# A change to a kernel

A Trainium2 kernel in Tile for eight cores. Each change is traced through the code before it is run; then its result is given, and at the end why.

## The inputs

From the reference program:

~~~python
kernel_name = 'mk_decoder_preln_d1_seqx_r4_4fdc66'
~~~

The reference program's inputs, by name, type and shape, before any split over the cores:

~~~text
x: bfloat16 [16, 256, 256]
ctx_1024: bfloat16 [16, 77, 256]
L0_attn_W: bfloat16 [256, 768]
L0_xattn_Wq: bfloat16 [256, 256]
L0_xattn_bq: bfloat16 [256]
L0_xattn_Wk: bfloat16 [256, 256]
L0_xattn_bk: bfloat16 [256]
L0_xattn_Wv: bfloat16 [256, 256]
L0_xattn_bv: bfloat16 [256]
L0_ffn_Wfc_s: bfloat16 [256, 1024]
L0_ffn_bfc_s: bfloat16 [1024]
L0_ffn_Wproj_s: bfloat16 [1024, 256]
L0_ffn_bproj_s: bfloat16 [256]
L0_ffn_Wr: bfloat16 [256, 8]
L0_ffn_Wfc: bfloat16 [8, 256, 1024]
L0_ffn_bfc: bfloat16 [8, 1024]
L0_ffn_Wproj: bfloat16 [8, 1024, 256]
L0_ffn_bproj: bfloat16 [8, 256]
~~~

## The kernel

This version passes the check below.

~~~python
import concourse.bass as bass
import concourse.tile as tile
from concourse import mybir
from concourse.libnrt import PhysicalAddress, get_dma_mask_from_physical
from concourse.masks import make_identity
from concourse.replica_groups import logical_to_physical_core_id
F32 = mybir.dt.float32
BF = mybir.dt.bfloat16
U32 = mybir.dt.uint32
I32 = mybir.dt.int32
ACT = mybir.ActivationFunctionType
ALU = mybir.AluOpType
AX = mybir.AxisListType
ET = mybir.EngineType
P = 128
NE = 8
NH = 8
def input_shard_spec():
    core = ("core_a", "core_b", "hbm")
    return {"x": (core, None, None), "ctx_1024": (core, None, None)}
ALT = {k: True for k in ("norm10", "norm11", "norm20", "norm21", "norm30", "norm31", "kT0", "kT1", "x10", "x11", "x20", "x21",
                          "evac100", "evac101", "evac110", "evac111", "evac200", "evac201", "evac210", "evac211",
                          "evac300", "evac301", "evac310", "evac311")}
ORDER = []
FILL = 24.0
CAP = 128
class Plan:
    @staticmethod
    def hop(a, b):
        if a == b:
            return 0.0 if a == "pe" else 0.13
        return 0.19 if "pe" in (a, b) else 0.145
    def __init__(self, bank_pools):
        self.steps, self.avail, self.banks = [], {}, bank_pools
        self.filler = None
    def ready(self, key, t):
        self.avail[key] = t
    def psum(self, name, shape, dt=F32, banks=None):
        return {"name": name, "shape": shape, "dt": dt, "banks": banks}
    def step(self, eng, cost, fn, r=(), w=(), pr=0.0):
        pr = ORDER[len(self.steps)] if len(self.steps) < len(ORDER) else pr
        self.steps.append({"e": eng, "c": cost, "fn": fn, "r": r, "w": w, "pr": pr})
    def emit(self):
        key = lambda k: ("psum", k["name"]) if isinstance(k, dict) else k
        last_w, readers, nbanks = {}, {}, len(self.banks)
        tiles, users = {}, {}
        for i, s in enumerate(self.steps):
            deps = set()
            s["t0"] = 0.0
            for k in s["r"]:
                k = key(k)
                assert k in last_w or k in self.avail, k
                deps.add(last_w.get(k))
                s["t0"] = max(s["t0"], self.avail.get(k, 0.0))
            for k in s["w"]:
                k = key(k)
                deps.add(last_w.get(k))
                deps.update(readers.get(k, ()))
            for k in s["r"]:
                readers.setdefault(key(k), []).append(i)
            for k in s["w"]:
                last_w[key(k)], readers[key(k)] = i, []
            s["deps"] = deps - {None, i}
            s["ps"] = [k for k in (*s["r"], *s["w"]) if isinstance(k, dict)]
            for k in s["ps"]:
                tiles[k["name"]] = k
                users.setdefault(k["name"], set()).add(i)
        tail = [0.0] * len(self.steps)
        for i in reversed(range(len(self.steps))):
            s = self.steps[i]
            tail[i] += s["c"]
            for d in s["deps"]:
                tail[d] = max(tail[d], tail[i] + self.hop(self.steps[d]["e"], s["e"]))
        end, start, free = {}, {}, {}
        bank_of, bank_free, left = {}, [0.0] * nbanks, {n: set(u) for n, u in users.items()}
        todo = set(range(len(self.steps)))
        while todo:
            cand = []
            for i in todo:
                s = self.steps[i]
                if not all(d in end for d in s["deps"]):
                    continue
                t = max(s["t0"], free.get(s["e"], 0.0))
                for d in s["deps"]:
                    t = max(t, end[d] + self.hop(self.steps[d]["e"], s["e"]))
                ok = True
                for k in s["ps"]:
                    if k["name"] not in bank_of:
                        av = [bank_free[b] for b in (k["banks"] or range(nbanks)) if bank_free[b] is not None]
                        ok = ok and bool(av)
                        t = max(t, min(av, default=0.0))
                if ok:
                    cand.append((t, i))
            assert cand, (bank_of, bank_free, [(self.steps[i]["e"], self.steps[i]["w"], self.steps[i]["ps"]) for i in todo if all(d in end for d in self.steps[i]["deps"])])
            t0, i0 = min(cand)
            e0 = self.steps[i0]["e"]
            t, i = min(((t, i) for t, i in cand if self.steps[i]["e"] == e0 and t <= t0 + 0.12),
                       key=lambda c: (self.steps[c[1]]["pr"], -tail[c[1]], c[1]))
            s = self.steps[i]
            for k in s["ps"]:
                if k["name"] not in bank_of:
                    b = min((b for b in (k["banks"] or range(nbanks)) if bank_free[b] is not None and bank_free[b] <= t),
                            key=lambda b: -bank_free[b])
                    bank_of[k["name"]], bank_free[b] = b, None
            start[i], end[i] = t, t + s["c"]
            free[s["e"]] = end[i]
            todo.remove(i)
            for k in s["ps"]:
                left[k["name"]].discard(i)
                if not left[k["name"]]:
                    left[k["name"]] = {-1}
                    bank_free[bank_of[k["name"]]] = max(end[u] for u in users[k["name"]]) + 0.19
        made = {}
        order = [(start[i], i, None) for i in start]
        if self.filler:
            pe = sorted((start[i], end[i]) for i in start if self.steps[i]["e"] == "pe")
            for (_, t), (u, _) in zip(pe, pe[1:]):
                if u - t > 0.2 and u < self.filler[1]:
                    order.append((t + 1e-6, -1, int((u - t) * 0.8 / 0.056)))
        for _, i, n in sorted(order, key=lambda o: o[0]):
            if i < 0:
                self.filler[0](n)
                continue
            s = self.steps[i]
            for k in s["ps"]:
                if k["name"] not in made:
                    made[k["name"]] = k["t"] = self.banks[bank_of[k["name"]]].tile(k["shape"], k["dt"], tag="b", name=k["name"])
            s["fn"]()
        return start, end
def kernel(tc, ins, outs):
    nc = tc.nc
    out = outs[0]
    with (
        tc.sbuf_pool(name="const", bufs=1) as cp,
        tc.sbuf_pool(name="work", bufs=1) as wp,
        tc.psum_pool(name="pb0", bufs=1) as pb0,
        tc.psum_pool(name="pb1", bufs=1) as pb1,
        tc.psum_pool(name="pb2", bufs=1) as pb2,
        tc.psum_pool(name="pb3", bufs=1) as pb3,
        tc.psum_pool(name="pb4", bufs=1) as pb4,
        tc.psum_pool(name="pb5", bufs=1) as pb5,
        tc.psum_pool(name="pacc", bufs=1) as pacc,
    ):
        pl = Plan([pb0, pb1, pb2, pb3, pb4, pb5])
        step, psum = pl.step, pl.psum
        mm, tr = nc.tensor.matmul, nc.tensor.transpose
        act, vec, pool = nc.scalar, nc.vector, nc.gpsimd
        def sb(name, shape, dt=F32):
            return wp.tile(shape, dt, name=name)
        x_sb = cp.tile([P, 2, 2, 256], BF, name="x_sb")
        wqkv = cp.tile([P, 2, 768], BF, name="wqkv")
        ctx = cp.tile([77, 2, 256], BF, name="ctx")
        wx = cp.tile([P, 3, 2, 256], BF, name="wx")
        nc.sync.dma_start(out=x_sb[:, 0], in_=ins["x"][0].rearrange("(p j) d -> p j d", j=2))
        nc.scalar.dma_start(out=wqkv[:], in_=ins["L0_attn_W"].rearrange("(c p) f -> p c f", p=P))
        nc.sync.dma_start(out=x_sb[:, 1], in_=ins["x"][1].rearrange("(p j) d -> p j d", j=2))
        nc.sync.dma_start(out=ctx[:], in_=ins["ctx_1024"].rearrange("b s d -> s b d"))
        for i, n in ((1, "L0_xattn_Wk"), (0, "L0_xattn_Wq"), (2, "L0_xattn_Wv")):
            nc.sync.dma_start(out=wx[:, i], in_=ins[n].rearrange("(c p) f -> p c f", p=P))
        nc.scalar.preload_act_table_set("natural_log_exp_and_others")
        zeros = cp.tile([P, 512], BF, name="zeros")
        nc.vector.memset(zeros[:], 0.0)
        eps = cp.tile([P, 1], F32, name="eps")
        nc.vector.memset(eps[:], 1e-5)
        ident = cp.tile([P, P], BF, name="ident")
        make_identity(nc, ident[:])
        ve = cp.tile([77, 2, 257], BF, name="ve")
        nc.vector.memset(ve[:, :, 256:257], 1.0)
        vv = wp.tile([P, 2, 2, 257], BF, name="vv")
        nc.vector.memset(vv[:, :, :, 256:257], 1.0)
        ones = cp.tile([P, P], BF, name="ones")
        nc.vector.memset(ones[:], 1.0)
        ones1 = ones[0:1, :]
        brow = cp.tile([76, P], BF, name="brow")
        nc.gpsimd.dma_start(out=brow[72:74, :], in_=ins["L0_xattn_bq"].rearrange("(t p) -> t p", p=P))
        nc.gpsimd.dma_start(out=brow[74:76, :], in_=ins["L0_xattn_bk"].rearrange("(t p) -> t p", p=P))
        nc.gpsimd.dma_start(out=brow[0:8, :], in_=ins["L0_ffn_bfc_s"].rearrange("(t p) -> t p", p=P))
        nc.gpsimd.dma_start(out=brow[8:72, :], in_=ins["L0_ffn_bfc"].rearrange("e (t p) -> (e t) p", p=P))
        bv = cp.tile([1, 256], BF, name="bv")
        nc.gpsimd.dma_start(out=bv[:], in_=ins["L0_xattn_bv"][None, :])
        wr = cp.tile([P, 2, NE], BF, name="wr")
        nc.gpsimd.dma_start(out=wr[:], in_=ins["L0_ffn_Wr"].rearrange("(c p) f -> p c f", p=P))
        b2 = cp.tile([NE, 256], BF, name="b2")
        nc.gpsimd.dma_start(out=b2[:], in_=ins["L0_ffn_bproj"][:, :])
        b2s = cp.tile([1, 2, 256], BF, name="b2s")
        for j in range(2):
            nc.gpsimd.dma_start(out=b2s[:, j], in_=ins["L0_ffn_bproj_s"][None, :])
        mhalf = cp.tile([P, 2], F32, name="mhalf")
        nc.gpsimd.memset(mhalf[:], -0.5)
        utri = cp.tile([P, P], BF, name="utri")
        nc.gpsimd.memset(utri[:], 1.0)
        nc.gpsimd.affine_select(out=utri[:], in_=utri[:], compare_op=ALU.is_gt, fill=0.0, base=0,
                                pattern=[[1, P]], channel_multiplier=-1)
        iob = cp.tile([P, 256], BF, name="iob")
        nc.gpsimd.iota(iob[:], pattern=[[1, 256]], base=0, channel_multiplier=0,
                       allow_small_or_imprecise_dtypes=True)
        iob1 = cp.tile([P, P], BF, name="iob1")
        nc.gpsimd.iota(iob1[:], pattern=[[1, P]], base=1, channel_multiplier=0,
                       allow_small_or_imprecise_dtypes=True)
        pos = cp.tile([P, 2], F32, name="pos")
        nc.gpsimd.iota(pos[:], pattern=[[P, 2]], base=0, channel_multiplier=1,
                       allow_small_or_imprecise_dtypes=True)
        info = cp.tile([P, 2, 2, NE, 2], BF, name="info")
        for b in range(2):
            nc.gpsimd.tensor_copy(info[:, b, :, :, 0], pos[:].unsqueeze(2).to_broadcast([P, 2, NE]))
        hts = [wp.tile([P, NH, P], BF, name=f"ht{i}") for i in range(3)]
        for i in range(3):
            nc.gpsimd.memset(hts[i][:], 0.0)
        w1 = [cp.tile([P, 2, 1024], BF, name=f"w1_{e}") for e in range(NE + 1)]
        w2 = [cp.tile([P, NH, 256], BF, name=f"w2_{e}") for e in range(NE + 1)]
        for e in range(NE + 1):
            s1 = ins["L0_ffn_Wfc_s"] if e == 0 else ins["L0_ffn_Wfc"][e - 1]
            s2 = ins["L0_ffn_Wproj_s"] if e == 0 else ins["L0_ffn_Wproj"][e - 1]
            nc.sync.dma_start(out=w1[e][:], in_=s1.rearrange("(c p) f -> p c f", p=P))
            nc.sync.dma_start(out=w2[e][:], in_=s2.rearrange("(t p) f -> p t f", p=P))
        for k, t in ((("x", 0), 2.35), (("x", 1), 4.6), ("wqkv", 3.9), ("ctx", 5.0), ("wk", 5.4), ("wq", 5.8), ("wv", 6.2),
                     ("brow", 7.2), ("bv", 10.4), ("wr", 13.6), ("b2", 15.2), ("b2s", 18.4), ("const", 9.5), ("ident", 2.9), ("expset", 2.3)):
            pl.ready(k, t)
        for e in range(NE + 1):
            pl.ready(("w1", e), 7.2 + 3.18 * e)
            pl.ready(("w2", e), 8.8 + 3.18 * e)
        xn = wp.tile([P, 2, 2, 256], BF, name="xn")
        xnT = [wp.tile([P, 2, 256], BF, name=f"xnT{b}") for b in range(2)]
        qT = [wp.tile([P, 2, 256], BF, name=f"qT{b}") for b in range(2)]
        kk = wp.tile([P, 2, 2, 256], BF, name="kk")
        kv = wp.tile([P, 2, 2, 257], BF, name="kv")
        x1 = wp.tile([P, 2, 2, 256], F32, name="x1")
        x2 = [wp.tile([P, 2, 256], F32, name=f"x2{b}") for b in range(2)]
        x2n = wp.tile([P, 2, 2, 256], BF, name="x2n")
        x2T = [wp.tile([P, 2, 256], BF, name=f"x2T{b}") for b in range(2)]
        x3n = [wp.tile([P, 2, 256], BF, name=f"x3n{b}") for b in range(2)]
        x3T = [wp.tile([P, 2, 256], BF, name=f"x3T{b}") for b in range(2)]
        yo = [wp.tile([P, 2, 256], BF, name=f"yo{b}") for b in range(2)]
        COLD, WARM = 1 / 1.9e3, 1 / 1.95e3
        def layernorm(n, b, src, skey, dst, dstT, pr, bf_src=False):
            st = sb(f"st{n}{b}", [P, 2, 6])
            mv = sb(f"mv{n}{b}", [P, 2, 2])
            rs = sb(f"rs{n}{b}", [P, 2])
            nm = sb(f"nm{n}{b}", [P, 1])
            for j in range(2):
                step("dve", 0.335, lambda j=j: vec.bn_stats(st[:, j], src[:, j]), [(*skey, j)], [("st", n, b, j)], pr)
            for j in range(2):
                step("dve", 0.075, lambda j=j: vec.bn_aggr(mv[:, j], st[:, j]), [("st", n, b, j)], [("mv", n, b, j)], pr)
            def rstd():
                act.activation(rs[:], mv[:, :, 1], ACT.Ln, bias=eps[:])
                act.activation(rs[:], rs[:], ACT.Exp, scale=-0.5)
            step("act", 0.36, rstd, [("mv", n, b, 0), ("mv", n, b, 1), "expset"], [("rs", n, b)], pr)
            step("dve", 0.23 if bf_src else 0.323,
                 lambda: vec.tensor_scalar(dst[:, 0], src[:, 0], mv[:, 0, 0:1], rs[:, 0:1], ALU.subtract, ALU.mult),
                 [("rs", n, b), ("mv", n, b, 0), (*skey, 0)], [("n", n, b, 0)], pr)
            if ALT[f"norm{n}{b}"]:
                step("dve", 0.07, lambda: vec.scalar_tensor_tensor(nm[:], mv[:, 1, 0:1], -1.0, rs[:, 1:2], ALU.mult, ALU.mult),
                     [("rs", n, b), ("mv", n, b, 1)], [("nm", n, b)], pr)
                step("act", 0.49, lambda: act.activation(dst[:, 1], src[:, 1], ACT.Identity, bias=nm[:], scale=rs[:, 1:2]),
                     [("rs", n, b), ("nm", n, b), (*skey, 1)], [("n", n, b, 1)], pr)
            else:
                step("act", 0.0, lambda: None, [("rs", n, b)], [("nm", n, b)], pr)
                step("dve", 0.23 if bf_src else 0.323,
                     lambda: vec.tensor_scalar(dst[:, 1], src[:, 1], mv[:, 1, 0:1], rs[:, 1:2], ALU.subtract, ALU.mult),
                     [("rs", n, b), ("mv", n, b, 1), (*skey, 1)], [("n", n, b, 1)], pr)
            for j in range(2):
                t = psum(f"lt{n}{b}{j}", [P, 2, P], BF)
                def tp(j=j, t=t):
                    for c in range(2):
                        tr(t["t"][:, c], dst[:, j, c * P:(c + 1) * P], ident[:])
                step("pe", 256 * COLD, tp, [("n", n, b, j), "ident"], [t], pr)
                if ALT[f"evac{n}{b}{j}"]:
                    step("act", 0.264, lambda j=j, t=t: act.copy(dstT[:, :, j * P:(j + 1) * P], t["t"][:]), [t], [("nT", n, b, j)], pr)
                else:
                    step("dve", 0.198, lambda j=j, t=t: vec.tensor_copy(dstT[:, :, j * P:(j + 1) * P], t["t"][:]), [t], [("nT", n, b, j)], pr)
        def elu1(name, n, dst, ps, view, dkey, pr):
            e = sb(f"e{name}", [P, n], BF)
            m = sb(f"m{name}", [P, n], BF)
            step("act", 0.051 + n / 1.2e3, lambda: act.activation(e[:], view(), ACT.Exp), [ps, "expset"], [("e", name)], pr)
            step("dve", 0.068 + n / 3.84e3, lambda: vec.tensor_scalar_min(m[:], e[:], 1.0), [("e", name)], [("m", name)], pr)
            step("dve", 0.068 + n / 0.96e3, lambda: vec.scalar_tensor_tensor(dst, view(), 1.0, m[:], ALU.add, ALU.max),
                 [ps, ("m", name)], [dkey], pr)
        def residual(name, op, z, zkey, src, skey, dst, dkey, pr):
            step("dve", 0.396, lambda: vec.scalar_tensor_tensor(dst[:, 0], op["t"][:, 0], z[:, 0:1], src[:, 0], ALU.mult, ALU.add),
                 [op, zkey, (*skey, 0)], [(*dkey, 0)], pr)
            if ALT[name]:
                t = sb(f"t{name}", [P, 256])
                step("act", 0.36, lambda: act.mul(t[:], op["t"][:, 1], z[:, 1:2]), [op, zkey], [("t", name)], pr)
                step("pool", 0.45, lambda: pool.tensor_add(dst[:, 1], t[:], src[:, 1]), [("t", name), (*skey, 1)], [(*dkey, 1)], pr)
            else:
                step("act", 0.0, lambda: None, [zkey], [("t", name)], pr)
                step("dve", 0.396, lambda: vec.scalar_tensor_tensor(dst[:, 1], op["t"][:, 1], z[:, 1:2], src[:, 1], ALU.mult, ALU.add),
                     [op, zkey, (*skey, 1)], [(*dkey, 1)], pr)
        def attn(b, pr):
            layernorm(1, b, x_sb[:, b], ("xs", b), xn[:, b], xnT[b], pr, True)
            qp = psum(f"qp{b}", [P, 2, 256])
            def qmm():
                for dc in range(2):
                    for Dc in range(2):
                        mm(qp["t"][:, dc], wqkv[:, Dc, dc * P:(dc + 1) * P], xnT[b][:, Dc], start=Dc == 0, stop=Dc == 1)
            for j in range(2):
                kp = psum(f"kp{b}{j}", [P, 512])
                def kmm(j=j, kp=kp):
                    for Dc in range(2):
                        mm(kp["t"][:], xnT[b][:, Dc, j * P:(j + 1) * P], wqkv[:, Dc, 256:768], start=Dc == 0, stop=Dc == 1)
                step("pe", 1024 * COLD, kmm, [("nT", 1, b, j), "wqkv"], [kp], pr)
                elu1(f"k{b}{j}", 256, kk[:, b, j], kp, lambda kp=kp: kp["t"][:, 0:256], ("kk", b, j), pr)
                step("act", 0.264, lambda j=j, kp=kp: act.copy(vv[:, b, j, 0:256], kp["t"][:, 256:512]), [kp], [("vv", b, j)], pr)
            step("pe", 1024 * COLD, qmm, [("nT", 1, b, 0), ("nT", 1, b, 1), "wqkv"], [qp], pr + 0.01)
            elu1(f"q{b}", 512, qT[b][:].rearrange("p a b -> p (a b)"), qp, lambda: qp["t"][:].rearrange("p a b -> p (a b)"), ("qT", b), pr)
            for dc in range(2):
                vp = psum(f"vp{b}{dc}", [P, 257])
                def kvmm(dc=dc, vp=vp):
                    for j in range(2):
                        mm(vp["t"][:], kk[:, b, j, dc * P:(dc + 1) * P], vv[:, b, j], start=j == 0, stop=j == 1)
                step("pe", 514 * COLD, kvmm, [("kk", b, 0), ("kk", b, 1), ("vv", b, 0), ("vv", b, 1)], [vp], pr)
                step("act", 0.265, lambda dc=dc, vp=vp: act.copy(kv[:, b, dc], vp["t"][:]), [vp], [("kv", b, dc)], pr)
            op = psum(f"op{b}", [P, 2, 256])
            dp = psum(f"dp{b}", [P, 2])
            z = sb(f"z{b}", [P, 2])
            def den():
                for j in range(2):
                    for dc in range(2):
                        mm(dp["t"][:, j:j + 1], qT[b][:, dc, j * P:(j + 1) * P], kv[:, b, dc, 256:257], start=dc == 0, stop=dc == 1)
            def rz():
                vec.tensor_scalar_add(z[:], dp["t"][:], 1e-6)
                vec.reciprocal(z[:], z[:])
            step("pe", 0.25, den, [("qT", b), ("kv", b, 0), ("kv", b, 1)], [dp], pr)
            step("dve", 0.27, rz, [dp], [("z", b)], pr)
            for j in range(2):
                def num(j=j):
                    for dc in range(2):
                        mm(op["t"][:, j], qT[b][:, dc, j * P:(j + 1) * P], kv[:, b, dc, 0:256], start=dc == 0, stop=dc == 1)
                step("pe", 512 * COLD, num, [("qT", b), ("kv", b, 0), ("kv", b, 1)], [op], pr)
            residual(f"x1{b}", op, z, ("z", b), x_sb[:, b], ("xs", b), x1[:, b], ("x1", b), pr)
        for b in range(2):
            for j in range(2):
                pl.ready(("xs", b, j), 2.4 if b == 0 else 4.7)
        ctxT = cp.tile([P, 2, 2, 77], BF, name="ctxT")
        wqT = cp.tile([P, 2, 256], BF, name="wqT")
        bcol = cp.tile([P, 76], F32, name="bcol")
        bqc = cp.tile([P, 2], BF, name="bqc")
        bk16 = cp.tile([P, 2], F32, name="bk16")
        kT = cp.tile([P, 2, 154], BF, name="kT")
        mT = cp.tile([P, 2, 154], BF, name="mT")
        crow = cp.tile([1, 154], BF, name="crow")
        def context(pr):
            for b in range(2):
                t = psum(f"ct{b}", [P, 2, 78], BF)
                def tp(b=b, t=t):
                    for c in range(2):
                        tr(t["t"][:, c, 0:77], ctx[:, b, c * P:(c + 1) * P], ident[0:77, 0:77])
                step("pe", 154 * COLD, tp, ["ctx", "ident"], [t], pr)
                step("act", 0.18, lambda b=b, t=t: act.copy(ctxT[:, :, b], t["t"][:, :, 0:77]), [t], [("ctxT", b)], pr)
            t = psum("wqt", [P, 2, 2, P], BF)
            def tq():
                for dc in range(2):
                    for Dc in range(2):
                        tr(t["t"][:, dc, Dc], wx[:, 0, Dc, dc * P:(dc + 1) * P], ident[:])
            step("pe", 512 * COLD, tq, ["wq", "ident"], [t], pr)
            step("act", 0.48, lambda: act.copy(wqT[:].rearrange("p a b -> p (a b)"), t["t"][:].rearrange("p a b c -> p (a b c)")), [t], ["wqT"], pr)
            tb = psum("bt", [P, 76], BF)
            step("pe", 76 * COLD, lambda: tr(tb["t"][:], brow[:], ident[0:76, 0:76]), ["brow", "ident"], [tb], pr)
            step("act", 0.12, lambda: act.copy(bcol[:], tb["t"][:]), [tb], ["bcol"], pr)
            step("pool", 0.13, lambda: pool.tensor_copy(bqc[:], bcol[:, 72:74]), ["bcol"], ["bqc"], pr)
            step("pool", 0.13, lambda: pool.tensor_scalar_mul(bk16[:], bcol[:, 74:76], 1.0 / 16), ["bcol"], ["bk16"], pr)
            for dc in range(2):
                kp = psum(f"ktp{dc}", [P, 154])
                def kmm(dc=dc, kp=kp):
                    for Dc in range(2):
                        mm(kp["t"][:], wx[:, 1, Dc, dc * P:(dc + 1) * P], ctxT[:, Dc].rearrange("p b s -> p (b s)"), start=Dc == 0, stop=Dc == 1)
                step("pe", 308 * COLD, kmm, ["wk", ("ctxT", 0), ("ctxT", 1)], [kp], pr)
                if ALT[f"kT{dc}"]:
                    step("act", 0.28, lambda dc=dc, kp=kp: act.activation(kT[:, dc], kp["t"][:], ACT.Identity, bias=bk16[:, dc:dc + 1], scale=1.0 / 16),
                         [kp, "bk16"], [("kT", dc)], pr)
                else:
                    step("dve", 0.285, lambda dc=dc, kp=kp: vec.tensor_scalar(kT[:, dc], kp["t"][:], bcol[:, 74 + dc:75 + dc], 1.0 / 16, ALU.add, ALU.mult),
                         [kp, "bcol"], [("kT", dc)], pr)
            mp = psum("mp", [P, 2, 154])
            def mmm():
                for Dc in range(2):
                    for dc in range(2):
                        mm(mp["t"][:, Dc], wqT[:, dc, Dc * P:(Dc + 1) * P], kT[:, dc], start=dc == 0, stop=dc == 1)
            step("pe", 616 * COLD, mmm, ["wqT", ("kT", 0), ("kT", 1)], [mp], pr)
            step("act", 0.31, lambda: act.copy(mT[:], mp["t"][:]), [mp], ["mT"], pr)
            cr = psum("cr", [1, 154])
            def crm():
                for dc in range(2):
                    mm(cr["t"][:], bqc[:, dc:dc + 1], kT[:, dc], start=dc == 0, stop=dc == 1)
            step("pe", 0.4, crm, ["bqc", ("kT", 0), ("kT", 1)], [cr], pr)
            step("act", 0.18, lambda: act.copy(crow[:], cr["t"][:]), [cr], ["crow"], pr)
            for b in range(2):
                vp = psum(f"vep{b}", [77, 256])
                def vmm(b=b, vp=vp):
                    for Dc in range(2):
                        mm(vp["t"][:], ctxT[:, Dc, b], wx[:, 2, Dc], start=Dc == 0, stop=False)
                    mm(vp["t"][:], ones1[:, 0:77], bv[:], start=False, stop=True)
                step("pe", 0.86, vmm, ["wv", "bv", ("ctxT", b)], [vp], pr + 0.02)
                step("act", 0.264, lambda b=b, vp=vp: act.copy(ve[:, b, 0:256], vp["t"][:]), [vp], [("ve", b)], pr + 0.02)
        def xattn(b, pr):
            layernorm(2, b, x1[:, b], ("x1", b), x2n[:, b], x2T[b], pr)
            sp = psum(f"sp{b}", [P, 2, 77])
            mx = sb(f"mx{b}", [P, 2])
            aa = sb(f"aa{b}", [P, 2, 77], BF)
            aT = sb(f"aT{b}", [77, 2, P], BF)
            for j in range(2):
                def smm(j=j):
                    for Dc in range(2):
                        mm(sp["t"][:, j], x2T[b][:, Dc, j * P:(j + 1) * P], mT[:, Dc, b * 77:(b + 1) * 77], start=Dc == 0, stop=False)
                    mm(sp["t"][:, j], ones1, crow[:, b * 77:(b + 1) * 77], start=False, stop=True)
                step("pe", 0.41, smm, [("nT", 2, b, j), "mT", "crow"], [sp], pr)
            step("dve", 0.225, lambda: vec.tensor_reduce(mx[:], sp["t"][:], axis=AX.X, op=ALU.max, negate=True), [sp], [("mx", b)], pr)
            for j in range(2):
                step("act", 0.208, lambda j=j: act.activation(aa[:, j], sp["t"][:, j], ACT.Exp, bias=mx[:, j:j + 1]),
                     [sp, ("mx", b), "expset"], [("aa", b, j)], pr)
            t = psum(f"at{b}", [77, 2, P], BF)
            def ta(j):
                tr(t["t"][:, j], aa[:, j], ident[:])
            for j in range(2):
                step("pe", 0.2, lambda j=j: ta(j), [("aa", b, j)], [t], pr)
            step("dve", 0.198, lambda: vec.tensor_copy(aT[:], t["t"][:]), [t], [("aT", b)], pr)
            op = psum(f"xo{b}", [P, 2, 256])
            dp = psum(f"xd{b}", [P, 2])
            z = sb(f"xz{b}", [P, 2])
            def den():
                for j in range(2):
                    mm(dp["t"][:, j:j + 1], aT[:, j], ve[:, b, 256:257], start=True, stop=True)
            def num():
                for j in range(2):
                    mm(op["t"][:, j], aT[:, j], ve[:, b, 0:256], start=True, stop=True)
            step("pe", 0.2, den, [("aT", b)], [dp], pr)
            step("pe", 512 * COLD, num, [("aT", b), ("ve", b)], [op], pr)
            step("dve", 0.075, lambda: vec.reciprocal(z[:], dp["t"][:]), [dp], [("xz", b)], pr)
            residual(f"x2{b}", op, z, ("xz", b), x1[:, b], ("x1", b), x2[b], ("x2", b), pr)
        acc = [pacc.tile([P, 2, 256], F32, name=f"acc{b}") for b in range(2)]
        pm = [wp.tile([P, 2, NE, P], BF, name=f"pm{b}") for b in range(2)]
        psh, ash, dsh, rts = {}, {}, {}, {}
        cfull = sb("cfull", [1, 2, NE])
        over = sb("over", [1, 1], I32)
        rks = {}
        cnts = [sb(f"cnt{b}", [1, NE], I32) for b in range(2)]
        gTs = [wp.tile([NE, 2, P], BF, name=f"gT{b}") for b in range(2)]
        def router(b, pr):
            layernorm(3, b, x2[b], ("x2", b), x3n[b], x3T[b], pr)
            lp = psum(f"lp{b}", [P, 2, NE])
            m8 = sb(f"m8{b}", [P, 2, NE])
            i8 = sb(f"i8{b}", [P, 2, NE], U32)
            i2 = sb(f"i2{b}", [P, 2, 2], BF)
            oh = sb(f"oh{b}", [P, 2, 2, NE], BF)
            sel = sb(f"sel{b}", [P, 2, NE], BF)
            d = sb(f"d{b}", [P, 2])
            rk1 = sb(f"rk1{b}", [P, 2, NE])
            cnt = cnts[b]
            gg = sb(f"gg{b}", [P, 2, 2])
            og = sb(f"og{b}", [P, 2, 2, NE])
            gb = sb(f"gb{b}", [P, 2, NE], BF)
            def lmm(j):
                for Dc in range(2):
                    mm(lp["t"][:, j], x3T[b][:, Dc, j * P:(j + 1) * P], wr[:, Dc], start=Dc == 0, stop=Dc == 1)
            for j in range(2):
                step("pe", 0.06, lambda j=j: lmm(j), [("nT", 3, b, j), "wr"], [lp], pr)
            for j in range(2):
                step("dve", 0.14, lambda j=j: vec.max(m8[:, j], lp["t"][:, j]), [lp], [("m8", b, j)], pr)
            for j in range(2):
                step("dve", 0.14, lambda j=j: vec.max_index(i8[:, j], m8[:, j], lp["t"][:, j]), [lp, ("m8", b, j)], [("i8", b, j)], pr)
            step("dve", 0.07, lambda: vec.tensor_copy(i2[:], i8[:, :, 0:2]), [("i8", b, 0), ("i8", b, 1)], [("i2", b)], pr)
            step("dve", 0.102, lambda: vec.tensor_tensor(oh[:], iob[:, 0:NE].unsqueeze(1).unsqueeze(1).to_broadcast([P, 2, 2, NE]),
                                                         i2[:].unsqueeze(3).to_broadcast([P, 2, 2, NE]), op=ALU.is_equal),
                 [("i2", b), "const"], [("oh", b)], pr)
            step("dve", 0.08, lambda: vec.tensor_add(sel[:], oh[:, :, 0], oh[:, :, 1]), [("oh", b)], [("sel", b)], pr)
            rk = psum(f"rk{b}", [P, 3, NE])
            def rmm():
                mm(rk["t"][:, 0], utri[:], sel[:, 0], start=True, stop=True)
                mm(rk["t"][:, 1], utri[:], sel[:, 1], start=True, stop=False)
                mm(rk["t"][:, 1], ones[:], sel[:, 0], start=False, stop=True)
                mm(rk["t"][:, 2], ones[:], sel[:, 0], start=True, stop=False)
                mm(rk["t"][:, 2], ones[:], sel[:, 1], start=False, stop=True)
            step("pe", 0.15, rmm, [("sel", b), "const"], [rk], pr)
            step("dve", 0.075, lambda: vec.tensor_scalar(cnt[:], rk["t"][0:1, 2], 1.0, 128.0, ALU.max, ALU.min), [rk], [("cnt", b)], pr)
            step("dve", 0.075, lambda: vec.tensor_copy(cfull[:, b], rk["t"][0:1, 2]), [rk], [("cfull", b)], pr + 0.4)
            rks[b] = rk1
            step("dve", 0.085, lambda: vec.scalar_tensor_tensor(rk1[:], rk["t"][:, 0:2], 1.0, sel[:], ALU.add, ALU.mult), [rk, ("sel", b)], [("rk1", b)], pr)
            for e in range(NE):
                on_dve = b == 0 and e < 3
                def pmk(e=e, on_dve=on_dve):
                    for j in range(2):
                        (vec if on_dve else pool).tensor_scalar(pm[b][:, j, e], iob1[:], rk1[:, j, e:e + 1], None, ALU.is_equal)
                step("dve" if on_dve else "pool", 0.33 if on_dve else 1.15, pmk, [("rk1", b), "const"], [("pm", b, e)], pr + 0.1 + 0.01 * e)
            step("dve", 0.07, lambda: vec.tensor_sub(d[:], m8[:, :, 0], m8[:, :, 1]), [("m8", b, 0), ("m8", b, 1)], [("d", b)], pr + 0.05)
            rts[b] = (d, oh, gg, og, gb)
        def shapes(b, pr):
            cnt = cnts[b]
            def shp(et, eng, sh):
                for h in range(2):
                    _, vals = nc.values_load_multi_w_load_instructions(
                        cnt[:, 4 * h:4 * h + 4], engines=(et,), min_val=1, max_val=128,
                        skip_runtime_bounds_check_because="clamped to 1..128 by the tensor_scalar that writes them")
                    hs = [eng.shape_register(b * NE + 4 * h + i) for i in range(4)]
                    eng.move_shape(hs, [[(1, r), (P, 2)] if eng is nc.vector else [(1, r)] for r in vals])
                    for i in range(4):
                        sh[b, 4 * h + i] = hs[i]
            for k, et, eng, sh in (("pe", ET.PE, nc.tensor, psh), ("act", ET.Activation, nc.scalar, ash), ("dve", ET.DVE, nc.vector, dsh)):
                step(k, 0.4, lambda et=et, eng=eng, sh=sh: shp(et, eng, sh), [("cnt", b), "gelu"], [("sh", k, b)], pr)
        def gates(b, gp):
            d, oh, gg, og, gb = rts[b]
            step("act", 0.1, lambda: act.activation(d[:], d[:], ACT.Tanh, scale=0.5), [("d", b), "gelu"], [("ed", b)], gp)
            step("dve", 0.07, lambda: vec.tensor_scalar(gg[:, :, 0], d[:], 0.5, 0.5, ALU.mult, ALU.add), [("ed", b)], [("g0", b)], gp)
            step("dve", 0.07, lambda: vec.tensor_scalar(gg[:, :, 1], d[:], -0.5, 0.5, ALU.mult, ALU.add), [("ed", b)], [("g1", b)], gp)
            step("dve", 0.1, lambda: vec.tensor_tensor(og[:], oh[:], gg[:].unsqueeze(3).to_broadcast([P, 2, 2, NE]), op=ALU.mult),
                 [("g0", b), ("g1", b), ("oh", b)], [("og", b)], gp)
            step("dve", 0.085, lambda: vec.tensor_add(gb[:], og[:, :, 0], og[:, :, 1]), [("og", b)], [("gbv", b)], gp)
            step("dve", 0.077, lambda: vec.tensor_copy(info[:, b, :, :, 1], gb[:]), [("gbv", b), "const"], [("gb", b)], gp)
            t = psum(f"gt{b}", [NE, 2, P], BF, (0, 1))
            def tg():
                for j in range(2):
                    tr(t["t"][:, j], gb[:, j], ident[:])
            step("pe", 0.4, tg, [("gbv", b)], [t], gp + 1)
            step("dve", 0.198, lambda: vec.tensor_copy(gTs[b][:], t["t"][:]), [t], [("gT", b)], gp + 1)
        hs = [sb(f"hs{b}", [P, NH, 256], BF) for b in range(2)]
        fw1, fw2, fh = sb("fw1", [P, 2, 1024], BF), sb("fw2", [P, NH, 256], BF), sb("fh", [P, NH, 256], BF)
        def shared(b, pr):
            step("pe", 0.4, lambda: mm(acc[b][:], ones1, b2s[:], start=True, stop=False), ["b2s", "gelu"], [("acc", b)], pr)
            for hp in range(NH // 2):
                ps = psum(f"sf{b}{hp}", [P, 2, 256], F32, FC1B)
                def f1(hp=hp, ps=ps):
                    for k in range(2):
                        ht = 2 * hp + k
                        for Dc in range(2):
                            mm(ps["t"][:, k], w1[0][:, Dc, ht * P:(ht + 1) * P], x3T[b][:, Dc], start=Dc == 0, stop=Dc == 1)
                step("pe", 1024 * WARM, f1, [("nT", 3, b, 0), ("nT", 3, b, 1), ("w1", 0)], [ps], pr)
                for k in range(2):
                    ht = 2 * hp + k
                    step("act", 0.358, lambda ht=ht, k=k, ps=ps: act.activation(hs[b][:, ht], ps["t"][:, k], ACT.Gelu_apprx_tanh, bias=bcol[:, ht:ht + 1]),
                         [ps, "bcol", "gelu"], [("hs", b, ht)], pr)
            def gb2():
                for j in range(2):
                    mm(acc[b][:, j], gTs[b][:, j], b2[:], start=False, stop=False)
            step("pe", 512 * WARM, gb2, [("gT", b), "b2"], [("acc", b)], pr + 0.05)
            for ht in range(NH):
                def f2(ht=ht):
                    for j in range(2):
                        mm(acc[b][:, j], hs[b][:, ht, j * P:(j + 1) * P], w2[0][:, ht], start=False, stop=False)
                step("pe", 512 * WARM, f2, [("hs", b, ht), ("w2", 0)], [("acc", b)], pr + 0.05)
        def overflow(pr):
            step("dve", 0.1, lambda: vec.tensor_reduce(over[:], cfull[:].rearrange("p b e -> p (b e)"), axis=AX.X, op=ALU.max),
                 [("cfull", 0), ("cfull", 1)], ["over"], pr)
            def branch():
                ov = nc.values_load(over[:], min_val=0, max_val=256,
                                    skip_runtime_bounds_check_because="a count of the 256 tokens of one batch")
                with tc.If(ov > CAP):
                    gr = sb("gr", [P, 2, 2, NE])
                    gc = sb("gc", [P, 2, 2])
                    bc = sb("bc", [P, NH])
                    for b in range(2):
                        vec.scalar_tensor_tensor(gr[:, b], rks[b][:], float(CAP), rts[b][4][:], ALU.is_gt, ALU.mult)
                    with tc.For_i(0, NE, 1) as e:
                        nc.sync.dma_start(out=fw1[:], in_=ins["L0_ffn_Wfc"][bass.ds(e, 1)].rearrange("o (c p) f -> p (o c) f", p=P))
                        nc.sync.dma_start(out=fw2[:], in_=ins["L0_ffn_Wproj"][bass.ds(e, 1)].rearrange("o (t p) f -> p (o t) f", p=P))
                        vec.tensor_copy(bc[:], bcol[:, bass.ds(e * NH + NH, NH)])
                        for b in range(2):
                            vec.tensor_copy(gc[:, b], gr[:, b, :, bass.ds(e, 1)].rearrange("p j o -> p (j o)"))
                        for b in range(2):
                            for ht in range(NH):
                                ps = pb2.tile([P, 256], F32, tag="b", name="ovf")
                                for Dc in range(2):
                                    mm(ps[:], fw1[:, Dc, ht * P:(ht + 1) * P], x3T[b][:, Dc], start=Dc == 0, stop=Dc == 1)
                                act.activation(fh[:, ht], ps[:], ACT.Gelu_apprx_tanh, bias=bc[:, ht:ht + 1])
                            for j in range(2):
                                ps = pb3.tile([P, 256], F32, tag="b", name="ovy")
                                for ht in range(NH):
                                    mm(ps[:], fh[:, ht, j * P:(j + 1) * P], fw2[:, ht], start=ht == 0, stop=ht == NH - 1)
                                vec.scalar_tensor_tensor(x2[b][:, j], ps[:], gc[:, b, j:j + 1], x2[b][:, j], ALU.mult, ALU.add)
            step("pe", 0.5, branch, ["over", ("gb", 0), ("gb", 1)] + [("hs", b, ht) for b in range(2) for ht in range(NH)], ["x2f"], pr)
        R = 4
        xss = [sb(f"xs{i}", [P, 2, P], BF) for i in range(R)]
        tgs = [sb(f"tg{i}", [P, 2]) for i in range(R)]
        gs = [sb(f"g{i}", [P, 256], BF) for i in range(R)]
        yts = [sb(f"yt{i}", [P, 2, P], BF) for i in range(R)]
        yss = [sb(f"ys{i}", [P, 256], BF) for i in range(R)]
        for i in range(R):
            pool.memset(yts[i][:], 0.0)
        def unit(b, e, pr):
            u = b * NE + e
            i = u % R
            xs, tg, g, yt, ys, hT = xss[i], tgs[i], gs[i], yts[i], yss[i], hts[u % 3]
            xg = psum(f"xg{u}", [P, 258], F32, (0,))
            def gather():
                r = psh[b, e]
                for Dc in range(2):
                    for j in range(2):
                        mm(xg["t"][:, Dc * P:(Dc + 1) * P].shape_from_register(r), x3n[b][:, j, Dc * P:(Dc + 1) * P],
                           pm[b][:, j, e].shape_from_register(r), start=j == 0, stop=j == 1)
                for j in range(2):
                    mm(xg["t"][:, 256:258], pm[b][:, j, e], info[:, b, j, e], start=j == 0, stop=j == 1)
            step("pe", 0.2, gather, [("n", 3, b, 0), ("n", 3, b, 1), ("pm", b, e), ("gb", b), ("sh", "pe", b), "gelu"], [xg], pr - 1.5)
            step("dve", 0.2, lambda: vec.tensor_copy(xs[:].shape_from_register(dsh[b, e]),
                                                     xg["t"][:, 0:256].rearrange("p (a b) -> p a b", a=2).shape_from_register(dsh[b, e])),
                 [xg, ("sh", "dve", b)], [("xsu", i)], pr - 1.5)
            step("dve", 0.07, lambda: vec.tensor_copy(tg[:], xg["t"][:, 256:258]), [xg], [("tg", i)], pr - 1)
            step("dve", 0.256, lambda: vec.tensor_scalar(g[:], iob[:], tg[:, 0:1], tg[:, 1:2], ALU.is_equal, ALU.mult), [("tg", i)], [("g", i)], pr)
            for hq in range(2):
                ps = psum(f"f{u}{hq}", [P, 4, P], F32, FC1B)
                def f1(hq=hq, ps=ps):
                    r = psh[b, e]
                    for k in range(4):
                        ht = 4 * hq + k
                        for Dc in range(2):
                            mm(ps["t"][:, k].shape_from_register(r), w1[e + 1][:, Dc, ht * P:(ht + 1) * P],
                               xs[:, Dc].shape_from_register(r), start=Dc == 0, stop=Dc == 1)
                step("pe", 0.28, f1, [("xsu", i), ("w1", e + 1), ("sh", "pe", b)], [ps], pr)
                def gl(hq=hq, ps=ps):
                    ra = ash[b, e]
                    for k in range(4):
                        ht = 4 * hq + k
                        c = (e + 1) * 8 + ht
                        act.activation(hT[:, ht].shape_from_register(ra), ps["t"][:, k].shape_from_register(ra),
                                       ACT.Gelu_apprx_tanh, bias=bcol[:, c:c + 1])
                step("act", 0.8, gl, [ps, "bcol", "gelu", ("sh", "act", b)], [("hT", u % 3, hq)], pr)
            yp = psum(f"y{u}", [P, 2, P], F32, (1, 0))
            def f2():
                r = psh[b, e]
                for dc in range(2):
                    for ht in range(NH):
                        mm(yp["t"][:, dc].shape_from_register(r), w2[e + 1][:, ht, dc * P:(dc + 1) * P],
                           hT[:, ht].shape_from_register(r), start=ht == 0, stop=ht == NH - 1)
            step("pe", 0.56, f2, [("hT", u % 3, 0), ("hT", u % 3, 1), ("w2", e + 1)], [yp], pr)
            step("dve", 0.2, lambda: vec.tensor_copy(yt[:].shape_from_register(dsh[b, e]), yp["t"][:].shape_from_register(dsh[b, e])), [yp], [("yt", i)], pr)
            yq = psum(f"q{u}", [P, 2, P], BF, (1, 0))
            def ty():
                for dc in range(2):
                    tr(yq["t"][:, dc], yt[:, dc], ident[:])
            step("pe", 256 * WARM, ty, [("yt", i)], [yq], pr)
            step("dve", 0.198, lambda: vec.tensor_copy(ys[:], yq["t"][:].rearrange("p a b -> p (a b)")), [yq], [("ys", i)], pr)
            last = e == NE - 1
            def comb():
                for j in range(2):
                    mm(acc[b][:, j], g[:, j * P:(j + 1) * P], ys[:], start=False, stop=last and j == 1)
            step("pe", 512 * WARM, comb, [("g", i), ("ys", i)], [("acc", b)], pr)
        rcv = wp.tile([P, 2, 8, 512], BF, name="rcv")
        ov = out.rearrange("(r b) (p j) d -> b r p j d", r=8, j=2)
        def send(cc, b, j0, j1):
            for arm in tc.SwitchCoreId([ET.Pool, ET.SP], n=256):
                lgc = arm.logical
                rank = lgc % 8
                me = int(arm) % 128
                if rank:
                    dst = logical_to_physical_core_id(lgc - rank, arm.node_id_4) % 128
                    pa = PhysicalAddress.from_phys(dst, node_id=arm.node_id_4)
                    cc.remote_dma(rcv[:, b, rank, j0 * 256:j1 * 256], yo[b][:, j0:j1].rearrange("p j d -> p (j d)"), remote_sem=cc.sems[b + j0], pid=pa.pnc,
                                  routing_id=pa.rid, dma_engine_mask=get_dma_mask_from_physical(me, dst))
                else:
                    if b == 0:
                        cc.wait_entry_barrier(synchronizes=[rcv[:]])
                    nc.sync.dma_start(out=ov[b, 0, :, j0:j1], in_=yo[b][:, j0:j1])
                    total = 0
                    for r in range(1, 8):
                        s = logical_to_physical_core_id(lgc + r, arm.node_id_4) % 128
                        total += bin(get_dma_mask_from_physical(s, me)).count("1")
                    cc.wait_inc(cc.sems[b + j0], total, acquire=[rcv[:, b, :, j0 * 256:j1 * 256]])
                    for j in range(j0, j1):
                        nc.sync.dma_start(out=ov[b, 1:8, :, j].rearrange("r p d -> p r d"), in_=rcv[:, b, 1:8, j * 256:j * 256 + 256])
        FC1B = (2, 3, 4, 5)
        def warmup(n):
            for _ in range(n):
                mm(acc[1][:, 0, 0:P], zeros[:, 0:P], zeros[:, 0:P], start=True, stop=True)
        step("pe", 3.4, lambda: warmup(30), [], [("acc", 1)], -1.0)
        pl.filler = (warmup, FILL)
        PB = 0.0
        PC = 0.2
        attn(0, 0.0)
        context(PC)
        xattn(0, 0.0)
        router(0, 0.0)
        attn(1, PB)
        xattn(1, PB)
        router(1, PB)
        step("act", 1.3, lambda: act.preload_act_table_set("gelu_apprx_tanh_and_others"), [], ["expset", "gelu"], 1.0)
        gates(0, 1.5)
        gates(1, 1.7)
        shapes(0, 2.5)
        shapes(1, 3.6)
        shared(0, 2.0)
        shared(1, 3.0)
        overflow(3.9)
        for b in range(2):
            for e in range(NE):
                unit(b, e, 4.0 + b * NE + e)
            for j in range(2):
                step("dve", 0.35, lambda b=b, j=j: vec.tensor_add(yo[b][:, j], acc[b][:, j], x2[b][:, j]), [("acc", b), "x2f"], [("yo", b, j)], 4.0 + b * NE + NE)
            if b == 0:
                step("pool", 0.0, lambda: send(cc, 0, 0, 2), [("yo", 0, 0), ("yo", 0, 1)], ["send"], 4.0 + NE)
            else:
                for j in range(2):
                    step("pool", 0.0, lambda j=j: send(cc, 1, j, j + 1), [("yo", 1, j)], ["send"], 4.0 + 2 * NE)
        with (
            tc.collective(replica_groups=[list(range(8))], shared_outs=[rcv[:]], sems=3) as cc,
            tc.manual_schedule(),
        ):
            pl.emit()
~~~

## The check

Each version is built for the chip and then run in the instruction-level simulator with its race detector on. The run must end, and the outputs must be finite and agree with the reference within bounds. A version can fail by a data race, a semaphore race, a deadlock, NaN or inf, wrong values, a read of memory that it has not written, or a refusal by the build. The simulator fills memory that was never written with NaN and refuses most reads of bytes that still belong to an earlier tile. Tile gives a tile its slot at its first write; tiles of one tag take their slots in the order in which the code first writes them, while other ready work may be reordered; a deadlock over slots is found when the kernel is built.

## Change 1, to the kernel above

~~~diff
--- before.py
+++ after.py
@@ -22,7 +22,6 @@
                           "evac100", "evac101", "evac110", "evac111", "evac200", "evac201", "evac210", "evac211",
                           "evac300", "evac301", "evac310", "evac311")}
 ORDER = []
-FILL = 24.0
 CAP = 128
 class Plan:
     @staticmethod
@@ -115,8 +114,8 @@
         if self.filler:
             pe = sorted((start[i], end[i]) for i in start if self.steps[i]["e"] == "pe")
             for (_, t), (u, _) in zip(pe, pe[1:]):
-                if u - t > 0.2 and u < self.filler[1]:
-                    order.append((t + 1e-6, -1, int((u - t) * 0.8 / 0.056)))
+                if u - t > 0.12 and u < start[self.filler[1]]:
+                    order.append((t + 1e-6, -1, int((u - t) * 0.9 / 0.056)))
         for _, i, n in sorted(order, key=lambda o: o[0]):
             if i < 0:
                 self.filler[0](n)
@@ -495,7 +494,7 @@
                     for i in range(4):
                         sh[b, 4 * h + i] = hs[i]
             for k, et, eng, sh in (("pe", ET.PE, nc.tensor, psh), ("act", ET.Activation, nc.scalar, ash), ("dve", ET.DVE, nc.vector, dsh)):
-                step(k, 0.4, lambda et=et, eng=eng, sh=sh: shp(et, eng, sh), [("cnt", b), "gelu"], [("sh", k, b)], pr)
+                step(k, 0.9 if k == "pe" else 0.4, lambda et=et, eng=eng, sh=sh: shp(et, eng, sh), [("cnt", b), "gelu"], [("sh", k, b)], pr)
         def gates(b, gp):
             d, oh, gg, og, gb = rts[b]
             step("act", 0.1, lambda: act.activation(d[:], d[:], ACT.Tanh, scale=0.5), [("d", b), "gelu"], [("ed", b)], gp)
@@ -514,7 +513,8 @@
         hs = [sb(f"hs{b}", [P, NH, 256], BF) for b in range(2)]
         fw1, fw2, fh = sb("fw1", [P, 2, 1024], BF), sb("fw2", [P, NH, 256], BF), sb("fh", [P, NH, 256], BF)
         def shared(b, pr):
-            step("pe", 0.4, lambda: mm(acc[b][:], ones1, b2s[:], start=True, stop=False), ["b2s", "gelu"], [("acc", b)], pr)
+            pl.filler = (warmup, len(pl.steps))
+            step("pe", 0.4, lambda: mm(acc[b][:], ones1, b2s[:], start=True, stop=False), ["b2s", "gelu"], [("acc", b)], 5.3 + 8 * b)
             for hp in range(NH // 2):
                 ps = psum(f"sf{b}{hp}", [P, 2, 256], F32, FC1B)
                 def f1(hp=hp, ps=ps):
@@ -530,15 +530,16 @@
             def gb2():
                 for j in range(2):
                     mm(acc[b][:, j], gTs[b][:, j], b2[:], start=False, stop=False)
-            step("pe", 512 * WARM, gb2, [("gT", b), "b2"], [("acc", b)], pr + 0.05)
+            step("pe", 512 * WARM, gb2, [("gT", b), "b2"], [("acc", b)], 5.4 + 8 * b)
             for ht in range(NH):
                 def f2(ht=ht):
                     for j in range(2):
                         mm(acc[b][:, j], hs[b][:, ht, j * P:(j + 1) * P], w2[0][:, ht], start=False, stop=False)
-                step("pe", 512 * WARM, f2, [("hs", b, ht), ("w2", 0)], [("acc", b)], pr + 0.05)
+                step("pe", 512 * WARM, f2, [("hs", b, ht), ("w2", 0)], [("acc", b)], 5.5 + 8 * b + 0.3 * ht)
         def overflow(pr):
             step("dve", 0.1, lambda: vec.tensor_reduce(over[:], cfull[:].rearrange("p b e -> p (b e)"), axis=AX.X, op=ALU.max),
                  [("cfull", 0), ("cfull", 1)], ["over"], pr)
+            op = psum("ovp", [P, 2, 256], F32, FC1B)
             def branch():
                 ov = nc.values_load(over[:], min_val=0, max_val=256,
                                     skip_runtime_bounds_check_because="a count of the 256 tokens of one batch")
@@ -556,16 +557,16 @@
                             vec.tensor_copy(gc[:, b], gr[:, b, :, bass.ds(e, 1)].rearrange("p j o -> p (j o)"))
                         for b in range(2):
                             for ht in range(NH):
-                                ps = pb2.tile([P, 256], F32, tag="b", name="ovf")
+                                ps = op["t"][:, 0]
                                 for Dc in range(2):
-                                    mm(ps[:], fw1[:, Dc, ht * P:(ht + 1) * P], x3T[b][:, Dc], start=Dc == 0, stop=Dc == 1)
-                                act.activation(fh[:, ht], ps[:], ACT.Gelu_apprx_tanh, bias=bc[:, ht:ht + 1])
+                                    mm(ps, fw1[:, Dc, ht * P:(ht + 1) * P], x3T[b][:, Dc], start=Dc == 0, stop=Dc == 1)
+                                act.activation(fh[:, ht], ps, ACT.Gelu_apprx_tanh, bias=bc[:, ht:ht + 1])
                             for j in range(2):
-                                ps = pb3.tile([P, 256], F32, tag="b", name="ovy")
+                                ps = op["t"][:, 1]
                                 for ht in range(NH):
-                                    mm(ps[:], fh[:, ht, j * P:(j + 1) * P], fw2[:, ht], start=ht == 0, stop=ht == NH - 1)
-                                vec.scalar_tensor_tensor(x2[b][:, j], ps[:], gc[:, b, j:j + 1], x2[b][:, j], ALU.mult, ALU.add)
-            step("pe", 0.5, branch, ["over", ("gb", 0), ("gb", 1)] + [("hs", b, ht) for b in range(2) for ht in range(NH)], ["x2f"], pr)
+                                    mm(ps, fh[:, ht, j * P:(j + 1) * P], fw2[:, ht], start=ht == 0, stop=ht == NH - 1)
+                                vec.scalar_tensor_tensor(x2[b][:, j], ps, gc[:, b, j:j + 1], x2[b][:, j], ALU.mult, ALU.add)
+            step("pe", 0.9, branch, ["over", ("gb", 0), ("gb", 1), ("sh", "pe", 0), ("sh", "pe", 1)], [op, "x2f"], pr)
         R = 4
         xss = [sb(f"xs{i}", [P, 2, P], BF) for i in range(R)]
         tgs = [sb(f"tg{i}", [P, 2]) for i in range(R)]
@@ -659,7 +660,6 @@
             for _ in range(n):
                 mm(acc[1][:, 0, 0:P], zeros[:, 0:P], zeros[:, 0:P], start=True, stop=True)
         step("pe", 3.4, lambda: warmup(30), [], [("acc", 1)], -1.0)
-        pl.filler = (warmup, FILL)
         PB = 0.0
         PC = 0.2
         attn(0, 0.0)
@@ -673,10 +673,10 @@
         gates(0, 1.5)
         gates(1, 1.7)
         shapes(0, 2.5)
-        shapes(1, 3.6)
+        shapes(1, 2.6)
         shared(0, 2.0)
         shared(1, 3.0)
-        overflow(3.9)
+        overflow(3.05)
         for b in range(2):
             for e in range(NE):
                 unit(b, e, 4.0 + b * NE + e)
~~~

### Trace

1. The hunks in order.
 - `FILL` is removed.
 - The filler test becomes `u - t > 0.12 and u < start[self.filler[1]]`, with factor 0.9. It touches PE order and the bank of `acc[1]`.
 - The PE `shapes` step costs 0.9 in the plan.
 - `shared` sets `pl.filler = (warmup, len(pl.steps))`. The acc opening, `gb2` and `f2` get later priorities (5.3, 5.4, 5.5 + 0.3·ht, each plus 8·b).
 - `overflow` takes one plan tile `ovp` [P,2,256] F32 from banks 2 to 5, in place of `pb2`/`pb3` tiles made in the loop. Its step loses the `hs` reads, gains `("sh","pe",0/1)` and writes `op`.
 - The old `pl.filler` line goes. `shapes(1)` moves to 2.6 and `overflow` to 3.05.

2. Names. `shared` uses `warmup` and `overflow` uses `FC1B`. Both are locals of `kernel` assigned before `shared(0, 2.0)` is called, so the closures resolve. `FILL` has no reader left: its only use, `pl.filler = (warmup, FILL)`, is deleted too.

3. Can the filler clear a live sum in `acc[1]`? `warmup` writes `acc[1][:, 0, 0:P]` with `start=True`, which the Trainium skill's PSUM page says clears bits over the whole 2 KiB bank. `shared(0)` sets the index first and `shared(1)` overwrites it, so `filler[1]` is the step that opens `acc[1]`. A filler is placed at `t + 1e-6`, at the end of one PE step and before the next start `u`, and needs `u < start[opening of acc[1]]`. The gap that ends at the opening itself has `u` equal and is refused, and later gaps have a larger `u`. Every filler is therefore emitted before the opening matmul.

4. Can the filler harm `acc[0]`? Suppose a filler did run while the `acc[0]` group is open. `acc` tiles are [P,2,256] F32, 2048 bytes a partition, one bank each. Six plan banks plus two make eight, so the clear stays in the bank of `acc[1]`. The filler matmuls use plain access patterns on `zeros`. The smallest count is int(0.12·0.9/0.056) = 1, so `n` is never negative.

5. Order inside `acc[b]`. Priorities put `f2` of the shared expert at 5.5 to 7.6 while unit 0 stands at 4. Could a `comb` run before the opening? Every one of these steps writes `("acc", b)`, and `deps.add(last_w.get(k))` chains them in step order: opening, `gb2`, `f2` 0..7, `comb` 0..7. Priority only chooses among steps whose deps are in `end`. The opening with `start=True` stays first and `last and j == 1` stays last.

6. Can the plan run out of banks now that `comb(0)` comes later? `yq(4)` holds bank 1 or 0 until `ys` slot 0 is free, which needs `comb(0)`, which needs `hs` 0..7. Those need `sf` tiles in banks 2 to 5. An `f` tile of a unit holds such a bank until `gl`, which may need `f2(u-3)` and thus bank 0 or 1. A ring would need about seven units in flight before `sf` finishes. `sf` stands at 2.0 and 3.0 against units at 4 and up, and units wait for `gelu`, written only after every reader of `expset`, the last layernorm of batch 1 included. Once `hs` exists, `f2` and `comb` need no new plan bank. The exact order cannot be run by hand, but no ring appears. `xg(u)` in bank 0 waits at most for `g(u-4)`, hence `comb(u-8)`, which takes no bank.

7. The `ovp` tile. `emit` makes it just before the branch with `k["t"] = self.banks[...].tile(...)`, at shape [P,2,256] F32, exactly one bank. Its only user is the branch step, so the planned bank is free of earlier users and later tiles are created after it. This replaces the reason for the `hs` waits: the old tiles took `pb2` and `pb3` outside the plan, so `sf` tiles had to be finished. Shared `f1` may now be emitted on either side of the branch without sharing a live slot.

8. Sums inside `ovp`. Trip e=0, b=0, ht=0: two matmuls into `[:, 0]`, start then stop, then `act.activation` reads it. ht=1 overwrites after that read, a WAR on one tile. After ht=7, `[:, 1]` gets eight matmuls, start at ht=0; its clear of the bank's bits meets a `[:, 0]` group already closed. VectorE reads `[:, 1]` before j=1 starts again. PE writing one half while ACT reads the other would collide, but both are one tensor and Tile serializes two engines on one bank within it. Trip e=7 is the same.

9. Does the earlier branch read anything unwritten? `x3T` and `bcol` precede `cnt`, hence `("sh","pe")`: `bcol` via `bk16`, `kT`, `mT` and the scores. `rts[b][4]` is `gb`, ordered by `("gb", b)`. `rks[b]` is `rk1`, which no listed key orders. `cfull` and `rk1` become ready on DVE from the same `rk`, and `rk1` has priority 0.0 against `pr + 0.4`. So `rk1` is picked first, and `over` needs `cfull`. The Gelu table is set, since the shape steps read `gelu`.

10. Results of the branch. It updates `x2[b]`, and both `yo` adds list `"x2f"`. `hs` is never touched there, `fh` being its own tile, so dropping those reads loses no data dependence. Act and DVE shape steps may follow the branch; units still list `("sh","act",b)` and `("sh","dve",b)`.

11. First write of `ovp` lies inside `tc.If` and `For_i`, and successors of its bank lie outside. The replaced `pb2` and `pb3` tiles were also first written there, and `fh` is a tile made outside and written inside. How Tile carries a release past an untaken branch is not printed, and no fault follows from the code shown.

12. Weighing. No certain fault was found. The riskiest new accesses are the filler clears of `acc[1]`, closed by `u < start[self.filler[1]]` with the index from `shared(1)`, and the `ovp` slot, closed by `[op, "x2f"]` in the step's writes. Remaining risk is a bank dead end in the plan or slot handling around the branch. The forecast is a pass.

Verdict before the run: it passes the check (chance of passing: 82 in 100).

### Result

The version passed the check.

## Why change 1 passed

A near version deadlocked:

~~~text
concourse.bass_interp.DeadlockException: Deadlock detected!
Tile ovf_1123 (needed by I-1100, BassTileConditionalBlock from kernel.py::545) is waiting for a slot of tag 'b' of pool 'pb2' (bufs=1); all of that tag's slots are held by sf12_1079.
If the tiles on a line above must be live at the same time, raise bufs= for their tag or give some of them another tag.
Core 0, ins I-1227, InstActivation from kernel.py::528 deadlocked waiting for instruction I-1100, BassTileConditionalBlock from kernel.py::545 to start in instruction I-1227
[cut]
~~~

From that version to this one (the hunks that bear on the fault; 4 others are left out):

~~~diff
--- before.py
+++ after.py
@@ -540,4 +540,5 @@
             step("dve", 0.1, lambda: vec.tensor_reduce(over[:], cfull[:].rearrange("p b e -> p (b e)"), axis=AX.X, op=ALU.max),
                  [("cfull", 0), ("cfull", 1)], ["over"], pr)
+            op = psum("ovp", [P, 2, 256], F32, FC1B)
             def branch():
                 ov = nc.values_load(over[:], min_val=0, max_val=256,
@@ -557,14 +558,14 @@
                         for b in range(2):
                             for ht in range(NH):
-                                ps = pb2.tile([P, 256], F32, tag="b", name="ovf")
+                                ps = op["t"][:, 0]
                                 for Dc in range(2):
-                                    mm(ps[:], fw1[:, Dc, ht * P:(ht + 1) * P], x3T[b][:, Dc], start=Dc == 0, stop=Dc == 1)
-                                act.activation(fh[:, ht], ps[:], ACT.Gelu_apprx_tanh, bias=bc[:, ht:ht + 1])
+                                    mm(ps, fw1[:, Dc, ht * P:(ht + 1) * P], x3T[b][:, Dc], start=Dc == 0, stop=Dc == 1)
+                                act.activation(fh[:, ht], ps, ACT.Gelu_apprx_tanh, bias=bc[:, ht:ht + 1])
                             for j in range(2):
-                                ps = pb3.tile([P, 256], F32, tag="b", name="ovy")
+                                ps = op["t"][:, 1]
                                 for ht in range(NH):
-                                    mm(ps[:], fh[:, ht, j * P:(j + 1) * P], fw2[:, ht], start=ht == 0, stop=ht == NH - 1)
-                                vec.scalar_tensor_tensor(x2[b][:, j], ps[:], gc[:, b, j:j + 1], x2[b][:, j], ALU.mult, ALU.add)
-            step("pe", 0.9, branch, ["over", ("gb", 0), ("gb", 1), ("sh", "pe", 0), ("sh", "pe", 1)], ["x2f"], pr)
+                                    mm(ps, fh[:, ht, j * P:(j + 1) * P], fw2[:, ht], start=ht == 0, stop=ht == NH - 1)
+                                vec.scalar_tensor_tensor(x2[b][:, j], ps, gc[:, b, j:j + 1], x2[b][:, j], ALU.mult, ALU.add)
+            step("pe", 0.9, branch, ["over", ("gb", 0), ("gb", 1), ("sh", "pe", 0), ("sh", "pe", 1)], [op, "x2f"], pr)
         R = 4
         xss = [sb(f"xs{i}", [P, 2, P], BF) for i in range(R)]
~~~

The easiest place to break is the branch. It no longer reads the `hs` keys, so the plan may emit it while shared-expert tiles are live.

The near version did this while taking its tiles outside the plan: `pb2.tile([P, 256], F32, tag="b", name="ovf")`. Its message says `ovf_1123`, needed by conditional block I-1100, waits for the single slot of `pb2`, held by `sf12_1079`. Activation I-1227 waits for I-1100 to start. I-1227 is likely the shared Gelu that reads `sf12`; the message does not name that pair. The block needs the slot, and the slot's release stands behind the block.

Here `op = psum("ovp", [P, 2, 256], F32, FC1B)` and `[op, "x2f"]` put the bank into the plan. A bank in use is `None` in `bank_free`, and is freed only at the latest `end[u]` of its users plus 0.19. So every user of the earlier tile is emitted before the branch. `ovp` is 2·256·4 = 2048 bytes, one bank.

The kernel before the change also used `pb2` and `pb3`, but the branch read all sixteen `("hs", b, ht)` keys, so every `sf` tile had been read first. The rule, one slot per tag at bufs=1 with first writes in code order, comes from the stated check and the message.

The trace in hindsight. The forecast was right, and step 7 decided it: it names the lost `hs` waits and the planned bank that replaces them.

Step 6 has two false phrases. "units at 4 and up" overlooks the gather and the `xs` copy, which stand at `pr - 1.5`: 2.5 for unit 0, ahead of the `sf` steps of batch 1 at 3.0. The unit `f1` steps, which take banks 2 to 5, do stand at 4 and up. The other is "waits at most for `g(u-4)`". The `xs` copy also reads `xg(u)` and writes `("xsu", i)`, so it waits for both `f1` steps of unit u-4, which take banks 2 to 5. Its "about seven units in flight" is an estimate without a count.

The other numbers hold: int(0.12·0.9/0.056) = 1, 5.5 + 0.3·7 = 7.6, and 6 + 2 banks.

The pass settles step 6's doubt about a bank dead end, and step 11's about slots around the branch, for this build and simulator. It settles nothing about the chip, which was not run.

To carry over. When a conditional block loses waits so that it may be scheduled earlier, list the PSUM slots it takes inside and check that every reader of each slot's previous tile is emitted before the block. A tile taken from a bufs=1 pool behind the back of a hand-made bank plan has no such guarantee.
